# A change to a kernel

A Trainium2 kernel in raw Bass. Each change is traced through the code before it is run; then its result is given, and at the end why.

## The inputs

From the reference program:

~~~python
kernel_name = 'mk_gnn_resnorm_d4_gnn_r8_c5eed4'
~~~

The reference program's inputs, by name, type and shape:

~~~text
x: float32 [6250, 256]
src: int32 [100000]
dst: int32 [100000]
edge_attr_3: float32 [100000, 3]
edge_type_16: int32 [100000]
edge_type_20: int32 [100000]
edge_type_32: int32 [100000]
edge_weight1: float32 [100000, 1]
L0_gnn_bases: float32 [8, 256, 256]
L0_gnn_w_comp: float32 [32, 8]
L1_gnn_weight: float32 [16, 256, 256]
L1_gnn_gate_weight: float32 [16, 256, 1]
L2_gnn_W: float32 [256, 256]
L2_gnn_a_src: float32 [8, 32]
L2_gnn_a_dst: float32 [8, 32]
L2_gnn_edge_W: float32 [256, 3]
L2_gnn_edge_b: float32 [256]
L2_gnn_bias: float32 [256]
L3_gnn_weight: float32 [20, 256, 256]
~~~

## The kernel

This version passes the check below. Parts that the changes do not touch are left out, as marked.

~~~python
from contextlib import ExitStack
import concourse.bass as bass
from concourse import mybir
F32 = mybir.dt.float32
F32R = mybir.dt.float32r
I32 = mybir.dt.int32
U8 = mybir.dt.uint8
BF16 = mybir.dt.bfloat16
ALU = mybir.AluOpType
ACT = mybir.ActivationFunctionType
AX = mybir.AxisListType
P = 128
D = 256
HEADS, HD = 8, 32
HROW = HEADS * (HD + 1)
GROW = HEADS + D
W2C = D + 2 * HEADS
BASES = 8
R0, R1, R3 = 32, 16, 20
BIG = 1.0e30
EPS = 1e-5
G = 8
U = 2 * G
RH = 4
RU = RH * G
FIELDS = 9
DST, SRC, T32, T16, T20, NORM, ATTR = range(7)
def build(nc, x, edges, dst_last, bases, w_compT, w1, gate1T, w2, w2T, a_src, a_dst, edge_wT,
          edge_b, bias2, w3, ident_one, out, stop=None):
    N = out.shape[0]
    NWIN = x.shape[0] // P
    NW1 = -(-N // P)
    TILES = edges.shape[0]
    STEPS = TILES + NW1 - 1
    SLOT = -(-STEPS // NW1)
    KP = -(-STEPS // RU) * RU
    KC = -(-KP // P)
    ITERS = KP // U
    RITERS = KP // RU
    QS = P // HEADS
    QM = KP // QS
    NSC = KP * HEADS
    BLK = 4
# ... lines 44 to 49 left out
    assert PAIRS + INNER == STEPS and EDGES % 8 == 0 and LEAD + TURN * NW1 >= TILES and SLOT * NW1 >= TILES + NW1 + 1
    assert all(m + k * (TILES - m) // NW1 <= min(TILES, LEAD + TURN * k) for m in range(EDGES + 1) for k in range(1, NW1 + 1))
    assert NWIN % 2 == 0 and KP + G <= KC * P and KP % QS == 0 and QM % BLK == 0 and KP < 256 * 4 and STEPS <= KP <= SLOT * NW1 and NW1 < 64
    table = nc.dram_tensor("table", (NW1 * P, R0 * D), F32).ap()
    attr_dram = nc.dram_tensor("attr_dram", (KC * P, 9, P), BF16).ap()
    place_dram = nc.dram_tensor("place_dram", (KP // G + 1, G * P), BF16).ap()
    rows_dram = nc.dram_tensor("rows_dram", (KP // G, P, G * GROW), F32).ap()
    ex_dram = nc.dram_tensor("ex_dram", (P, QM // BLK, QS, BLK * HEADS), F32).ap()
    x3_dram = nc.dram_tensor("x3_dram", (NW1 * P, D), F32).ap()
    table3 = nc.dram_tensor("table3", (NW1 * P, R3 * D), F32).ap()
    gat_table = nc.dram_tensor("gat_table", (NW1 * P, GROW), F32).ap()
    table1 = nc.dram_tensor("table1", (NW1 * P, R1 * D), F32).ap()
    step_src = nc.dram_tensor("step_src", (P, KP), F32).ap()
    step_dst = nc.dram_tensor("step_dst", (P, KP), F32).ap()
    walk_dst = nc.dram_tensor("walk_dst", (P, KP), F32).ap()
    x1_dram = nc.dram_tensor("x1_dram", (NW1 * P, D), F32).ap()
    x2_dram = nc.dram_tensor("x2_dram", (NW1 * P, D), F32).ap()
    with ExitStack() as ctx:
# ... lines 68 to 75 left out
        XF = sb("X", [P, max(NWIN * D, NW1 * GROW)])
        X = XF[:, 0:NWIN * D].rearrange("p (w c) -> p w c", c=D)
        A, A_r = sb_both("A", [P, 2 * NSC + 16])
        W, W_r = sb_both("W", [P, 2 * NSC])
        dloc = sb("dloc", [P, KP + G])
        norm = sb("norm", [P, KP + G])
        srcf, srcf_r = sb_both("srcf", [P, KP])
        type_words, type_words_r = sb_both("types", [P, 3 * KP // 4])
        types = type_words[:, :].bitcast(U8).rearrange("p (n k) -> p n k", n=3)
        idx = sb("idx", [P, KP + RU], I32)
        win = sb("win", [1, KP], U8)
        walk_win = sb("walk_win", [1, KP], U8)
        order = sb("order", [1, 64 + PAIRS], U8)
        ring, ring_r = sb_both("ring", [P, U, GROW])
# ... lines 90 to 92 left out
        enc = A[:, NSC + 64:NSC + 64 + 4 * HROW].rearrange("p (n e c) -> p n e c", n=2, e=2)
        prod = A[:, NSC + 1280:NSC + 1280 + 4 * HROW].rearrange("p (n e c) -> p n e c", n=2, e=2)
        work, work_r = sb_both("work", [P, 2048])
        ident = sb("ident", [P, P])
# ... lines 97 to 100 left out
        S = sb("S", [P, G, HEADS])
# ... lines 102 to 106 left out
        col = sb("col", [P, 8])
        ps = ctx.enter_context(nc.psum_tensor("ps", [P, 8, 512], F32))
# ... lines 109 to 124 left out
        l_table = [t[:, 0:R0 * D].rearrange("p (r o) -> p r o", r=R0) for t in (A, XF)]
# ... lines 126 to 130 left out
        l_x = [XF[:, R0 * D + u * 512:R0 * D + (u + 1) * 512].rearrange("p (w c) -> p w c", w=2) for u in range(2)]
# ... lines 132 to 135 left out
        assert BASES * 2 * OS == P and R0 * D + SLOTS * 512 <= 2 * NSC and 4 * BW + SLOTS * 512 <= 2 * NSC and R0 * D + 1024 <= NWIN * D
        assert 2 * CC == 512 and OQ == 8
        alpha = A[:, 0:NSC].rearrange("p (k h) -> p k h", h=HEADS)
# ... lines 139 to 142 left out
        def row_halves(more):
            m = more.rearrange("p (s c) -> p s c", c=GROW)
            return [ring[:, 0:G, :], ring[:, G:U, :], m[:, 0:G, :], m[:, G:U, :]]
        score_rows = row_halves(A[:, 2 * NSC - U * GROW:2 * NSC])
        CH = 4
        CHUNKS = KP // CH
        WS = 2 * R3 * D
        S_BANKS = R3 * D // 512
        s_acc = XF[:, 0:NW1 * GROW].rearrange("p (w c) -> p w c", c=GROW)
        s_rows = [ring[:, c * CH:(c + 1) * CH, :] for c in range(U // CH)]
# ... lines 153 to 156 left out
        HW_ = 2 * GROW
        s_row_high = [t.rearrange("p (s c) -> p s c", c=GROW) for t in (
            A_r[:, 2 * NSC + 16 - HW_:2 * NSC + 16], work_r[:, 1152:1152 + HW_], srcf_r[:, 0:HW_], type_words_r[:, 0:HW_])]
        s_row_low = [ring_r[:, m * 2:m * 2 + 2, :] for m in range(U // 2)]
        s_xt_high_of, s_xt_low_of = (work_r[:, at:at + 512].rearrange("p (u c n) -> p u c n", u=2, c=2) for at in (128, 640))
        s_ex = work[:, 0:4 * CH * HEADS].rearrange("p (c k h) -> p c k h", c=4, h=HEADS)
# ... lines 163 to 166 left out
        assert WS + WS // 4 <= 2 * NSC + 16 - HW_ and HW_ <= 3 * KP // 4 and 4 * CH * HEADS <= 128
        assert KP % CH == 0 and BLK == CH and WS + WS // 4 <= 2 * NSC and S_BANKS % 2 == 0
# ... lines 169 to 187 left out
        bias_row = work[:, 1568:1568 + D]
        part, rest = targets1[0:96, 0:HROW // 2].bitcast(BF16), targets1[0:96, HROW // 2:HROW // 2 + HROW]
        src_kept = A[:, 5000:5000 + KP]
        SB1 = 4
        F_LOWS = [(0, 1), (0, 3), (0, 6), (0, 9), (0, 12), (1, 4), (1, 8), (1, 10)]
        F_TICKS = (1, 2, 4, 6, 8, 9, 11, 13)
        assert TURN == 14
        BANK_TICKS = [1 + b * 15 // (R3 * D // 512) for b in range(R3 * D // 512)]
        assert 2048 + 2 * W2C <= 5000 and 1024 + 2 * W2C <= 1568
        assert 8 * 512 == R1 * D and WF + 6 * 2 * D + G * P <= 2 * NSC and WF + 4096 + 1024 <= 2 * NSC + 16
        assert NSC + 1280 + 4 * HROW <= 2 * NSC - U * GROW
        alphaT = W[:, 0:NSC]
        keyT = XF[:, 8:8 + NSC]
        key_copies = [XF[:, 16 + NSC + u * 512:16 + NSC + (u + 1) * 512] for u in range(2)]
        maxT = W[:, NSC:2 * NSC]
        penalty = XF[:, 7:8 + NSC]
        prefix = A[:, NSC + 8:2 * NSC + 8]
        span = KC * P
        scratch = R0 * D + 1024
        dl_i = XF[0:NW1, scratch:scratch + TILES].bitcast(I32)
        dl_f = XF[0:NW1, scratch + 784:scratch + 784 + TILES]
        k_f = XF[0:NW1, scratch + 1568:scratch + 1568 + span]
        below = XF[0:NW1, scratch + 1568 + span:scratch + 1568 + 2 * span]
        junk = below[:, 0:TILES]
        flat_ring = ring[:, :, :].rearrange("p s c -> p (s c)")
        rec = [XF[:, scratch + u * FIELDS * P:scratch + (u + 1) * FIELDS * P].rearrange("p (f e) -> p f e", f=FIELDS) for u in range(3)]
        wB = flat_ring[:, 512:512 + KP]
# ... lines 215 to 219 left out
        assert TILES <= 784 and scratch + 1568 + 2 * span <= NWIN * D and scratch + 3 * FIELDS * P <= NWIN * D and KP <= 832 and 4032 + P <= U * GROW
        w128_i = small[0:NW1, 0:1].bitcast(I32)
        (w128_f, first_tile, last_tile, count, inner, key, rank, first2, end2, new, ahead, distinct, first_in, lo, hi,
# ... lines 223 to 231 left out
        inner_of = XF[0:NW1, scratch:scratch + span]
        edge_of = XF[0:NW1, scratch + span:scratch + span + P]
        pair_first, pair_last, pair_of, entry_of = (XF[0:NW1, scratch + 1024 + n * PAIRS:scratch + 1024 + (n + 1) * PAIRS] for n in range(4))
        inner_place = XF[0:NW1, scratch + 1024 + 4 * PAIRS:scratch + 1024 + 4 * PAIRS + EDGES]
# ... lines 236 to 247 left out
        u_iota, u_ident, u_below, u_tile, u_recf, u_full, u_free, u_attr = (
            sem("u_" + n) for n in ("iota", "ident", "below", "tile", "recf", "full", "free", "attr"))
# ... lines 250 to 301 left out
        assert EDGES * D <= WF + 4096 and G * P + EDGES * D <= 2 * NSC and NR == 16
        v_src, v_dst, v_kept, v_idx, v_walk = (sem("v_" + n) for n in ("src", "dst", "kept", "idx", "walk"))
# ... lines 304 to 311 left out
        m_copied, m_turned, m_evac, m_below, m_exp, m_back, m_out, m_cols, m_row, m_kept = (sem("m_" + n) for n in (
            "copied", "turned", "evac", "below", "exp", "back", "out", "cols", "row", "kept"))
        QB = QM // BLK
        s_row = [sem(f"s_row{c}") for c in range(U // CH)]
        s_ex_in = [sem(f"s_ex_in{c}") for c in range(4)]
        s_exp, s_weighed, s_marked, s_done, s_added, s_ln = (sem("s_" + n) for n in ("exp", "weighed", "marked", "done", "added", "ln"))
# ... lines 318 to 341 left out
        def _(sp):
# ... lines 343 to 345 left out
            def layer0_transfers(_):
# ... lines 347 to 352 left out
                def store_block(k, w):
# ... lines 354 to 356 left out
                    for u in range(2):
                        sp.dma_start(rows[2 * k + w, u], (A, XF)[w][:, u * (R0 // 2) * D:(u + 1) * (R0 // 2) * D]).then_inc(l_t_free[w], 16)
                def store_parts(c):
                    n = min(P, KP + G - c * P)
                    here = min(P, KP - c * P)
# ... lines 362 to 384 left out
            def head_loads():
# ... lines 386 to 389 left out
                    for c in range(2):
                        load(w2ext[:, c, HEADS:HEADS + D], w2T[c * P:(c + 1) * P, :])
                        load(w2nat[:, c, :], w2[c * P:(c + 1) * P, :])
                    sp.wait_ge(z_zero, 1)
                    with nc.allow_non_contiguous_dma(reason="a few hundred words"):
                        for h in range(HEADS):
# ... lines 396 to 406 left out
            def fused_transfers(_):
# ... lines 408 to 423 left out
                sp.dma_start(walk_dst[:, 0:STEPS], dloc[:, 0:STEPS]).then_inc(v_kept, 16)
# ... lines 425 to 449 left out
            def gat_transfers(wk):
# ... lines 451 to 463 left out
                for k in range(NW1):
# ... lines 465 to 472 left out
                    sp.dma_start(gat_rows[bass.ds(at[k], 1)].squeeze(0), gat_stage[:, k % 2, 0:GROW]).then_inc(g_stored[k % 2], 16)
# ... lines 474 to 476 left out
            def spill(_):
                sp.dma_start(dloc[:, 0:KP], step_dst).then_inc(v_dst, 16)
                sp.wait_ge(v_dst, 16)
# ... lines 480 to 486 left out
                with sp.Fori(0, RITERS) as i:
                    for h in range(RH):
# ... lines 489 to 491 left out
                        sp.dma_start(rows_dram[bass.ds(i * RH + h, 1)].squeeze(0).rearrange("p (s c) -> p s c", c=GROW),
# ... lines 493 to 495 left out
            def keep_ex(_):
                for i in range(QB):
                    sp.wait_ge(m_out, i + 1)
                    sp.dma_start(ex_dram[:, i].rearrange("p q c -> p (q c)"), W[:, NSC + i * 512:NSC + (i + 1) * 512]).then_inc(m_kept, 16)
                sp.wait_ge(m_kept, 16 * QB)
            def sum_transfers(_):
# ... lines 502 to 512 left out
                def load_rows(c):
                    if c >= 4:
                        sp.wait_ge(s_done, CH * (c - 3))
                        sp.wait_ge(s_exp, c - 3)
                        sp.wait_ge(s_weighed, c - 3)
                    sp.dma_start(s_ex[:, c % 4], ex_dram[:, c % QB, c // QB, :].rearrange("p (k h) -> p k h", h=HEADS)
                                 ).then_inc(s_ex_in[c % 4], 16)
                    half = c % 2 * CH * GROW
                    sp.dma_start(s_rows[c % 4], rows_dram[c // 2, :, half:half + CH * GROW].rearrange("p (s c) -> p s c", c=GROW)
                                 ).then_inc(s_row[c % 4], 16)
# ... lines 523 to 525 left out
                for c in range(4):
                    load_rows(c)
                for b in range(S_BANKS):
                    if b >= 2:
                        sp.wait_ge(s_w_low, b - 1)
                    for c in range(2):
                        sp.dma_start(s_raw[b % 2][:, c, :].rearrange("p (r o) -> p r o", o=D),
                                     w3[2 * b:2 * b + 2, c * P:(c + 1) * P, :].rearrange("r p o -> p r o")).then_inc(s_raw_in[b % 2], 16)
                    if b == 1:
                        load_x(0)
                        load_x(1)
                    if b in (2, 3, 5, 8):
                        load_rows(4 + (2, 3, 5, 8).index(b))
                for k in range(NW1 + 2):
                    p, q = k - 1, k - 2
                    for j in range(SLOT):
                        s = k * SLOT + j
                        c = s // CH + 3
                        if s % CH == 0 and 8 <= c < CHUNKS:
                            load_rows(c)
                        if j == 10 and 0 <= p < NW1:
                            g = 2 * NW1 + p
                            sp.wait_ge(f_normed, g + 1)
                            sp.dma_start(x3_rows[bass.ds(at[p], 1)].squeeze(0), f_xs[:, g % 2, :]).then_inc(f_x_out[g % 2], 16)
                            if p + 2 < NW1:
                                load_x(p + 2)
                        if j == 11 and q >= 0:
                            store_unit(q, 0)
                        if j == 2 and q >= 1:
                            store_unit(q - 1, 1)
                store_unit(NW1 - 1, 1)
                sp.wait_ge(s_done, STEPS)
# ... lines 558 to 585 left out
        def _(pool):
            def layer0_records(_):
                pool.memset(ident[:, :], 0.0).then_inc(u_ident, 1)
                pool.wait_ge(u_ident, 1)
                pool.affine_select(out=ident[:, :], in_=ident[:, :], compare_op=ALU.not_equal, fill=1.0,
# ... lines 591 to 596 left out
                pool.iota(col[:, 7:8], [[0, 1]], base=0, channel_multiplier=1,
# ... lines 598 to 632 left out
            def clear(_):
                pool.wait_ge(m_below, 1)
                pool.memset(XF[:, 0:NW1 * GROW], 0.0)
            def weigh(_):
                def weighed(c):
                    rows_ = s_rows[c % 4][:, :, HEADS:GROW].rearrange("p k (h d) -> p k h d", d=HD)
                    pool.wait_ge(s_row[c % 4], 16 * (c // 4 + 1))
                    pool.wait_ge(s_ex_in[c % 4], 16 * (c // 4 + 1))
                    pool.tensor_tensor(rows_, rows_, s_ex[:, c % 4].unsqueeze(3).to_broadcast([P, CH, HEADS, HD]), ALU.mult).then_inc(s_weighed, 1)
# ... lines 642 to 646 left out
                for c in range(CHUNKS):
                    if c + 1 < CHUNKS:
# ... lines 649 to 654 left out
        def _(dve):
            done = [0]
            def ch(ins):
                ins.then_inc(dve_done, 1)
                done[0] += 1
                dve.wait_ge(dve_done, done[0])
            def steps_of_windows(t):
                def spread(out_, value):
                    ch(dve.tensor_scalar(out_, ident[0:NW1, 0:NW1], value, None, ALU.mult))
                def total(out_, rows_, weight=None):
                    if weight is not None:
                        ch(dve.tensor_tensor(product, weight, rows_, ALU.mult))
                        rows_ = product
                    ch(dve.tensor_reduce(out_, rows_, AX.X, ALU.add))
# ... lines 669 to 681 left out
                if t == 8:
                    ch(dve.tensor_scalar(window, w128_f, 1.0 / P, None, ALU.mult))
# ... lines 684 to 690 left out
                if t == 10:
                    ch(dve.tensor_tensor(new, last_tile, first_tile, ALU.not_equal))
                    ch(dve.tensor_tensor(new, new, is_first, ALU.max))
                    ch(dve.tensor_scalar(tmp, is_last, -1.0, 1.0, ALU.mult, ALU.add))
                    ch(dve.tensor_tensor(new, new, tmp, ALU.mult))
                if t == 11:
                    ch(dve.scalar_tensor_tensor(key, inner, 64.0, window, ALU.mult, ALU.add))
                    spread(diag_key, key)
                    spread(diag_inner, inner)
                if t == 12:
# ... lines 701 to 703 left out
                    ch(dve.tensor_scalar(window_rows, ones_rows, window, None, ALU.mult))
                    dve.sem_inc(u_keys, 1)
                if t == 24:
                    dve.wait_ge(u_full, 1)
                    ch(dve.tensor_scalar(before_it, key_row, key, 0.0, ALU.is_lt, ALU.add, accum_out=rank))
# ... lines 709 to 720 left out
                if t == 28:
                    ch(dve.tensor_scalar(below, k_f, first2, None, ALU.is_ge))
                    ch(dve.scalar_tensor_tensor(below, k_f, end2, below, ALU.is_lt, ALU.mult))
# ... lines 724 to 728 left out
                if t == 30:
                    ch(dve.tensor_scalar(inner_of, k_f, lo, None, ALU.is_ge))
                    ch(dve.scalar_tensor_tensor(inner_of, k_f, hi, inner_of, ALU.is_lt, ALU.mult))
                if t == 31:
                    ch(dve.scalar_tensor_tensor(tmp, ahead, 1.0, new, ALU.add, ALU.mult))
# ... lines 734 to 736 left out
                if t == 32:
                    ch(dve.scalar_tensor_tensor(at_first, window, -1.0, ahead, ALU.add, ALU.add))
                    ch(dve.scalar_tensor_tensor(at_last, at_first, 2.0, new, ALU.add, ALU.mult))
# ... lines 740 to 746 left out
                if t == 34:
                    ch(dve.tensor_scalar(entry_of, pair_first, ahead1, None, ALU.mult))
                    ch(dve.scalar_tensor_tensor(entry_of, pair_last, ahead, entry_of, ALU.mult, ALU.add))
                    ch(dve.tensor_tensor(inner_place, inner_of[:, 0:EDGES], k_f[:, 0:EDGES], ALU.mult))
                    ch(dve.tensor_tensor(entry_of[:, EDGES:PAIRS], entry_of[:, EDGES:PAIRS], inner_place, ALU.add))
                    dve.sem_inc(u_below, 1)
                half = span // 2
                if t in (42, 45):
                    c = (t - 42) // 3
                    n = min(half, KP - c * half)
                    dve.wait_ge(u_full, 2 + c)
                    ch(dve.tensor_copy(wB[:, c * half:c * half + n], ps[:, 0, 0:n]))
                    dve.sem_inc(u_free, 1)
                if t == 48:
                    dve.wait_ge(u_full, 4)
                    ch(dve.tensor_copy(dloc[:, PAIRS:COL + half], ps[:, 0, EDGES:half]))
                    dve.sem_inc(u_free, 1)
                if t == 53:
                    dve.wait_ge(u_full, 5)
                    ch(dve.tensor_copy(dloc[:, COL + half:STEPS], ps[:, 0, 0:TILES - half]))
                    dve.sem_inc(u_free, 1)
                if t == 57:
                    dve.wait_ge(u_full, 6)
                    ch(dve.tensor_copy(dloc[:, 0:PAIRS], ps[:, 0, 0:PAIRS]))
                    ch(dve.tensor_copy(order[0:1, 64:64 + PAIRS], ps[0:1, 0, P:P + PAIRS]))
                    ch(dve.tensor_scalar(select, ps[0:EDGES, 0, P:P + PAIRS], col[0:EDGES, 7:8], None, ALU.is_equal))
                if t == 58:
# ... lines 774 to 776 left out
                    ch(dve.tensor_scalar(tile_row, tiles[:, :, 1], float(P), None, ALU.mult))
                    ch(dve.tensor_tensor(tile_f, tiles[:, :, 0], step_f, ALU.add))
                    ch(dve.tensor_scalar(step_tile, tile_f, float(TILES - 1), None, ALU.min))
                if t == 59:
# ... lines 781 to 785 left out
                    ch(dve.tensor_copy(walk_win[0:1, 0:STEPS], dloc[0:1, 0:STEPS]))
            def records_of_walk(c, j):
# ... lines 788 to 795 left out
                if j == 9:
                    dve.wait_ge(u_full, len(U_EARLY) + 1 + 2 * c)
                    ch(dve.scalar_tensor_tensor(dloc[:, there], dloc[:, there], -float(P), ps[:, 0, skip:n], ALU.mult, ALU.add))
# ... lines 799 to 803 left out
                if j == 14:
# ... lines 805 to 807 left out
                    if c == 0:
                        ch(dve.scalar_tensor_tensor(dloc[:, 0:PAIRS], dloc[:, 0:PAIRS], -float(P), ps[:, 0, 2 * P:2 * P + PAIRS], ALU.mult, ALU.add))
# ... lines 810 to 812 left out
            def records_of_steps(c, j):
                n = min(P, KP - c * P)
# ... lines 815 to 827 left out
                if j == 9:
                    dve.wait_ge(u_full, len(U_EARLY) + 2 * KC + 1 + c)
                    ch(dve.scalar_tensor_tensor(out_[:, 0, 0:n], wB[:, here], -float(P), ps[:, 0, 0:n], ALU.mult, ALU.add))
# ... lines 831 to 840 left out
            def places_of_edges(j):
                if j == 6:
                    ch(dve.memset(idx[:, KP:KP + RU], 0.0))
                if j == 7:
                    ch(dve.scalar_tensor_tensor(idx[:, 0:TILES], srcf[:, 0:TILES], float(R0), types[:, walk0.tcol, 0:TILES], ALU.mult, ALU.add))
            def layer0(_):
# ... lines 847 to 849 left out
                ch(dve.tensor_reduce(comb_place, ident[:, :].rearrange("p (g o) -> p o g", o=OS), AX.X, ALU.add))
                dve.tensor_tensor(comb_raw.rearrange("p (r o) -> p r o", o=OS), comb_row.unsqueeze(2).to_broadcast([P, R0, OS]),
                                  comb_place.unsqueeze(1).to_broadcast([P, R0, OS]), ALU.mult).then_inc(c_made, 1)
# ... lines 853 to 917 left out
            def normalise_row(g):
# ... lines 919 to 922 left out
                dve.tensor_scalar(f_xs[:, g % 2, :], f_xin[:, g % 2, :], moments[:, g % 2, 0:1], moments[:, g % 2, 3:4],
                                  ALU.subtract, ALU.mult).then_inc(f_normed, 1)
            def fused_steps(wk, acc_, marks_, banks, rows, dst):
                def mark(n):
                    c = column(n)
                    return dve.tensor_scalar(marks_[:, n % G, :], iota[:, :], dst[:, c:c + 1], norm[:, c:c + 1], ALU.is_equal,
                                             ALU.mult).then_inc(wk.onehot_ready, 1)
# ... lines 930 to 953 left out
            def fused(wk):
                ch(dve.memset(X[:, :, :], 0.0))
# ... lines 956 to 969 left out
                def rows(k, j):
# ... lines 971 to 975 left out
                    row_norm(wk, 0, p, j, X)
# ... lines 977 to 982 left out
                fused_steps(wk, X, f_marks, SB, rows, dloc)
                dve.wait_ge(f_xt_ready, NW1)
            def gat(wk):
                dve.scalar_tensor_tensor(idx[:, 0:TILES], srcf[:, 0:TILES], float(wk.rels), types[:, wk.tcol, 0:TILES], ALU.mult, ALU.add).then_inc(v_idx, 1)
# ... lines 987 to 989 left out
                ch(dve.memset(X[:, :, :], 0.0))
# ... lines 991 to 1000 left out
                def rows(k, j):
# ... lines 1002 to 1006 left out
                    row_norm(wk, 1, p, j, X)
# ... lines 1008 to 1013 left out
                fused_steps(wk, X, e_marks, SB1, rows, dloc)
                dve.wait_ge(g_xt, NW1)
            def last(wk):
                dve.wait_ge(v_walk, 16)
                ch(dve.memset(A[:, 0:NWIN * D], 0.0))
                def rows(k, j):
# ... lines 1020 to 1024 left out
                    if j == 7:
                        at = register_of(order, p, NW1 - 1)
                        dve.wait_ge(f_ln, 3 * g + 3)
                        dve.tensor_scalar(last_acc[:, bass.ds(at, 1), :].squeeze(1), f_xin[:, g % 2, :], moments[:, g % 2, 0:1], moments[:, g % 2, 3:4],
                                          ALU.subtract, ALU.mult).then_inc(f_normed, 1)
                fused_steps(wk, last_acc, last_marks, SB1, rows, srcf)
                dve.wait_ge(f_normed, 4 * NW1)
            def heads():
# ... lines 1033 to 1040 left out
                for c in range(2):
                    dve.wait_ge(z_ps, c + 1)
                    ch(dve.tensor_copy(w2ext[:, c, 0:HEADS], ps[:, 7, 16 * c:16 * c + HEADS]))
                    ch(dve.tensor_copy(w2ext[:, c, HEADS + D:W2C], ps[:, 7, 16 * c + HEADS:16 * c + 2 * HEADS]))
                dve.sem_inc(g_moved, 1)
            def scores(_):
                dve.wait_ge(v_src, 16)
                ch(dve.tensor_copy(idx[:, 0:KP], src_kept))
                for h in range(RH):
                    dve.tensor_copy(ix[:, h, :], idx[:, h * G:(h + 1) * G]).then_inc(gs_ready, 1)
                ch(dve.memset(attrT[:, :, :], 0.0))
                for j in range(3):
                    ch(dve.memset(attrT[32 * j:32 * j + 10, :, :], 1.0))
                dve.sem_inc(a_ones, 1)
                dve.sem_inc(a_prod, 2)
                dve.sem_inc(a_red, 2)
                dve.sem_inc(a_alpha, 1)
                dv = dloc[:, 0:KP].rearrange("p (q m) -> p q m", q=QS)
                dve.wait_ge(v_dst, 16)
                for i in range(QB):
                    if i >= 2:
                        dve.wait_ge(m_turned, i - 1)
                    for b in range(BLK):
                        key = key_copies[i % 2][:, b * P:(b + 1) * P].rearrange("p (q h) -> p q h", h=HEADS)
                        ins = dve.tensor_copy(key, dv[:, :, i * BLK + b:i * BLK + b + 1].to_broadcast([P, QS, HEADS]))
                    ins.then_inc(m_copied, 1)
                targets = [onehot[:, :, :].rearrange("p k e -> p (k e)"), targets1[:, :]]
                def breaks():
                    dve.wait_ge(m_evac, QB)
                    ch(dve.tensor_copy(col[:, 1:2], keyT[:, 0:1]))
                    ch(dve.tensor_copy(col[:, 2:3], keyT[:, NSC - 1:NSC]))
                    ch(dve.tensor_tensor(penalty[:, 1:NSC], keyT[:, 1:NSC], keyT[:, 0:NSC - 1], ALU.not_equal))
                    ch(dve.tensor_scalar(penalty[:, 1:NSC], penalty[:, 1:NSC], -BIG, None, ALU.mult))
                    ch(dve.tensor_reduce(col[:, 0:1], penalty[:, 1:NSC], AX.X, ALU.min))
                    ch(dve.memset(penalty[:, 0:1], -BIG))
                def target_matrices(i, h):
                    dve.wait_ge(a_attr[h % 2], i * (64 * RH // 2) + (h // 2 * 64 + 64))
                    dve.tensor_scalar(targets[h % 2], place[:, h % 2, :], col[:, 7:8], None, ALU.is_equal).then_inc(a_targets, 1)
                target_matrices(0, 0)
                breaks()
                with dve.Fori(0, RITERS) as i:
                    for h in range(RH):
                        def reduce_pair(n, q):
                            dve.wait_ge(a_prod, n + 3)
                            if q == 0:
                                dve.wait_ge(a_alpha, i * RH + (h + 1))
                            dve.tensor_reduce(S[:, 2 * q:2 * q + 2, :], prod[:, q % 2].rearrange("p e (h d) -> p e h d", d=HD + 1),
                                              AX.X, ALU.add).then_inc(a_red, 1)
                        for q in range(4):
# ... lines 1090 to 1093 left out
                            dve.tensor_tensor(prod[:, q % 2], enc[:, q % 2], ps[:, 4 + 2 * (q % 2):6 + 2 * (q % 2), 0:HROW],
                                              ALU.mult).then_inc(a_prod, 1)
# ... lines 1096 to 1102 left out
                        dve.tensor_tensor(alpha[:, bass.ds(i * RU + h * G, G), :], S[:, :, :],
                                          score_rows[h][:, :, 0:HEADS], ALU.add).then_inc(a_alpha, 1)
# ... lines 1105 to 1107 left out
            def softmax(_):
                av = A[:, 0:NSC].rearrange("p (q m h) -> p q m h", q=QS, h=HEADS)
                for i in range(QB):
                    u = i % 2
                    if i >= 2:
                        dve.wait_ge(m_turned, QB + i - 1)
                    for b in range(BLK):
                        dst = work[:, u * 512 + b * P:u * 512 + (b + 1) * P].rearrange("p (q h) -> p q h", h=HEADS)
                        ins = dve.scalar_tensor_tensor(dst, av[:, :, i * BLK + b, :], 0.2, av[:, :, i * BLK + b, :], ALU.mult, ALU.max)
                    ins.then_inc(m_copied, 1)
                dve.scalar_tensor_tensor(idx[:, 0:TILES], srcf[:, 0:TILES], float(walk3.rels), types[:, walk3.tcol, 0:TILES],
                                         ALU.mult, ALU.add).then_inc(v_idx, 1)
                dve.wait_ge(m_evac, 2 * QB)
                ch(dve.tensor_tensor_scan(prefix, penalty[:, 0:NSC], alphaT, -BIG, ALU.add, ALU.max))
                ch(dve.tensor_copy(col[:, 3:4], prefix[:, NSC - 1:NSC]))
                dve.sem_inc(m_cols, 1)
                dve.wait_ge(m_row, 1)
                ch(dve.tensor_copy(rowv(0, 4), ps[0:1, 0, 0:4 * P]))
                whole, fk, lk, tail, link, nlink, pen_q, car = (rowv(n, 1) for n in range(8))
                H8 = HEADS
                ch(dve.memset(link, 0.0))
                ch(dve.tensor_tensor(link[:, H8:P], fk[:, H8:P], lk[:, 0:P - H8], ALU.is_equal))
                ch(dve.tensor_scalar(link, link, -1.0, BIG, ALU.add, ALU.mult))
                ch(dve.memset(nlink, -BIG))
# ... lines 1132 to 1135 left out
                def carries(lnk, ends, rev, out_row):
                    ch(dve.tensor_tensor(pen_q, lnk, whole, ALU.add))
                    for src_, dst_ in ((pen_q, a_hq), (ends, b_hq)):
                        v = src_.rearrange(by_head, h=HEADS)
                        v = v[:, :, ::-1] if rev else v
                        ch(dve.tensor_copy(dst_.rearrange(hq, h=HEADS), v))
                    ch(dve.tensor_tensor_scan(c_hq, a_hq, b_hq, -BIG, ALU.add, ALU.max))
                    ch(dve.memset(out_row, -BIG))
                    o = out_row.rearrange(by_head, h=HEADS)
                    cv = c_hq.rearrange(hq, h=HEADS)
                    if rev:
                        ch(dve.tensor_copy(o[:, :, 0:QS - 1], cv[:, :, 0:QS - 1][:, :, ::-1]))
                    else:
                        ch(dve.tensor_copy(o[:, :, 1:QS], cv[:, :, 0:QS - 1]))
# ... lines 1150 to 1152 left out
                ch(dve.tensor_copy(col[:, 4:7], ps[:, 1, 0:3]))
                ch(dve.tensor_copy(penalty[:, 0:1], col[:, 4:5]))
                ch(dve.tensor_copy(penalty[:, NSC:NSC + 1], col[:, 5:6]))
                ch(dve.tensor_tensor_scan(prefix, penalty[:, 0:NSC], alphaT, col[:, 6:7], ALU.add, ALU.max))
                ch(dve.tensor_tensor_scan(maxT[:, ::-1], penalty[:, 1:NSC + 1][:, ::-1], prefix[:, ::-1], -BIG, ALU.add, ALU.max))
                ch(dve.tensor_copy(col[:, 3:4], maxT[:, 0:1]))
# ... lines 1159 to 1164 left out
                ch(dve.tensor_copy(col[:, 6:7], ps[:, 1, 0:1]))
                ch(dve.tensor_tensor_scan(maxT[:, ::-1], penalty[:, 1:NSC + 1][:, ::-1], prefix[:, ::-1], col[:, 6:7], ALU.add, ALU.max))
# ... lines 1167 to 1171 left out
                for i in range(QB):
                    if i + 2 < QB:
# ... lines 1174 to 1176 left out
                    dve.tensor_copy(W[:, NSC + i * 512:NSC + (i + 1) * 512].rearrange("p (q b h) -> p b q h", q=QS, h=HEADS),
                                    ps[:, 2 + i % 2, :].rearrange("p (b q h) -> p b q h", b=BLK, h=HEADS)).then_inc(m_out, 1)
                dve.wait_ge(m_out, QB)
            def attention_sum(_):
                def mark(c):
                    dve.tensor_tensor(s_marks[:, c % 2 * CH:(c % 2 + 1) * CH, :], s_iota.unsqueeze(1).to_broadcast([P, CH, P]),
                                      dloc[:, c * CH:(c + 1) * CH].unsqueeze(2).to_broadcast([P, CH, P]), ALU.is_equal).then_inc(s_marked, 1)
# ... lines 1184 to 1187 left out
                def residual(p, j):
# ... lines 1189 to 1192 left out
                    if j == 0:
                        dve.wait_ge(s_added, min(STEPS, SLOT * (p + 1)))
                        window_of[0] = register_of(order, p, NW1 - 1)
                        dve.tensor_scalar(inverse, s_acc[:, bass.ds(window_of[0], 1), 0:HEADS].squeeze(1), 1e-10, None, ALU.max).then_inc(s_ln, 1)
# ... lines 1197 to 1199 left out
                    if j == 2:
# ... lines 1201 to 1204 left out
                        dve.tensor_tensor(heads_of, s_acc[:, bass.ds(window_of[0], 1), HEADS:GROW].squeeze(1).rearrange("p (h d) -> p h d", d=HD),
                                          inverse.unsqueeze(2).to_broadcast([P, HEADS, HD]), ALU.mult).then_inc(s_ln, 1)
# ... lines 1207 to 1225 left out
                for k in range(NW1 + 1):
                    p = k - 1
                    for j in range(SLOT):
                        s = k * SLOT + j
                        if s < STEPS:
                            c = s // CH
                            if s + 1 < STEPS:
                                window_next = register_of(win, s + 1, NW1 - 1)
                            dve.wait_ge(s_done, s + 1)
# ... lines 1235 to 1237 left out
                            dve.tensor_tensor(a, a, ps[:, s % SB, 0:GROW], ALU.add).then_inc(s_added, 1)
                            window = window_next
                            if s % CH == CH - 1 and c + 2 < CHUNKS:
# ... lines 1241 to 1256 left out
        def _(act):
            def layer0_copies(_):
                act.wait_ge(c_made, 1)
                act.activation(comb_high, comb_raw, ACT.Copy).then_inc(c_high, 1)
                act.wait_ge(loaded, seen[0])
                for c in range(2):
                    for h in range(2):
                        for s in range(2):
                            act.activation(b_high_parts[:, c, h, s], raw_turned[:, c, h, s], ACT.Copy).then_inc(b_split_high, 1)
                def high_x(k):
# ... lines 1267 to 1269 left out
                    act.activation(l_xt_high[k % 2], ps[:, 0, :].rearrange("p (c n) -> p c n", c=2), ACT.Copy).then_inc(x_high, 1)
                def high_xb(k, q):
# ... lines 1272 to 1275 left out
                    act.activation(l_high[m % SLOTS], ps[:, 1 + m % 2, :].rearrange("p (h n) -> p h n", h=2), ACT.Copy).then_inc(xb_high, 1)
                def to_table(t):
# ... lines 1278 to 1281 left out
                    act.activation(table_place(t, 0), comb_bank(t, 0).rearrange("p (h r o) -> p h r o", h=2, o=OS), ACT.Copy).then_inc(l_act, 1)
# ... lines 1283 to 1295 left out
            def fused_copies(wk):
                for b in range(8):
                    bank = slice(b * 512, (b + 1) * 512)
                    act.wait_ge(f_raw_in[b % 2], 32 * (b // 2 + 1))
                    act.activation(f_high[:, :, bank], f_raw[b % 2], ACT.Copy).then_inc(f_w_high, 1)
# ... lines 1301 to 1303 left out
                def evacuate_bank(q, b):
# ... lines 1305 to 1311 left out
                    for i in range(2):
                        ins = act.activation(f_unit[v][:, (b % 4) * 512 + i * D:(b % 4) * 512 + (i + 1) * D], bank[:, i * D:(i + 1) * D],
                                             ACT.Copy, scale=gate[:, q % 2, 2 * b + i:2 * b + i + 1])
# ... lines 1315 to 1330 left out
            def gat_copies(wk):
                for p in range(NW1):
                    _, (at,) = nc.values_load_multi_w_load_instructions(
                        order[0:1, p:p + 1], engines=[act.engine], min_val=0, max_val=NW1 - 1,
                        skip_runtime_bounds_check_because="the order is a permutation of the windows")
                    deviation(NW1 + p)
                    act.wait_ge(g_out, p + 1)
                    if p >= 2:
                        act.wait_ge(g_stored[p % 2], 16 * (p // 2))
                    bank = ps[:, SB1 + 1 + p % 2, :]
                    row = hbuf[:, bass.ds(at, 1), :].squeeze(1).rearrange("p (h d) -> p h d", d=HD + 1)
                    act.activation(gat_stage[:, p % 2, :], bank[:, 0:W2C], ACT.Copy).then_inc(g_row, 1)
                    act.activation(row[:, :, 0:HD], bank[:, HEADS:HEADS + D].rearrange("p (h d) -> p h d", d=HD), ACT.Copy).then_inc(g_hbuf, 1)
                    act.activation(row[:, :, HD:HD + 1], bank[:, HEADS + D:W2C].unsqueeze(2), ACT.Copy).then_inc(g_hbuf, 1)
                act.wait_ge(g_hbuf, 2 * NW1)
            def scores(_):
                for i in range(QB):
                    act.wait_ge(m_turned, i + 1)
                    act.activation(keyT[:, i * 512:(i + 1) * 512], ps[:, 6 + i % 2, :], ACT.Copy).then_inc(m_evac, 1)
                act.sem_inc(a_relu, 2)
                for h in range(RH):
                    act.sem_inc(a_spill[h], 16)
                with act.Fori(0, ITERS) as i:
                    for q in range(G):
                        n, e = i * G + q, q % 2
                        act.wait_ge(a_encps, n + 1)
                        act.wait_ge(a_prod, n + 1)
                        act.activation(enc[:, e], ps[:, 2 * e:2 * e + 2, 0:HROW], ACT.Relu).then_inc(a_relu, 1)
            def softmax(_):
                for i in range(QB):
                    act.wait_ge(m_turned, QB + i + 1)
                    act.activation(W[:, i * 512:(i + 1) * 512], ps[:, 2 * (i % 2), :], ACT.Copy).then_inc(m_evac, 1)
                for i in range(QB):
# ... lines 1364 to 1366 left out
                    act.activation(work[:, i % 2 * 512:(i % 2 + 1) * 512], W[:, i * 512:(i + 1) * 512], ACT.Exp).then_inc(m_exp, 1)
            def sum_copies(_):
                def exps(c):
                    act.wait_ge(s_row[c % 4], 16 * (c // 4 + 1))
                    act.wait_ge(s_ex_in[c % 4], 16 * (c // 4 + 1))
                    act.activation(s_rows[c % 4][:, :, 0:HEADS], s_ex[:, c % 4], ACT.Copy).then_inc(s_exp, 1)
                def row_high(m):
                    act.wait_ge(s_exp, m // 2 + 1)
                    act.wait_ge(s_weighed, m // 2 + 1)
                    if m >= 4:
                        act.wait_ge(s_done, 2 * (m - 4) + 2)
                    act.activation(s_row_high[m % 4], ring[:, m % 8 * 2:m % 8 * 2 + 2, :], ACT.Copy).then_inc(s_split_high, 1)
                def high(b):
                    bank = slice(b * 512, (b + 1) * 512)
                    act.wait_ge(s_raw_in[b % 2], 32 * (b // 2 + 1))
                    act.activation(s_high[:, :, bank], s_raw[b % 2], ACT.Copy).then_inc(s_w_high, 1)
                def evacuate_bank(q, b):
                    v, n = b // (S_BANKS // 2), b % (S_BANKS // 2)
                    if n == 0 and q >= 1:
                        act.wait_ge(s_unit_free[v], 16 * q)
                    act.wait_ge(s_bank_full, S_BANKS * q + b + 1)
                    act.activation(s_unit[v][:, n * 512:(n + 1) * 512], ps[:, SB + 1 + (S_BANKS * q + b) % SBANKS, :], ACT.Copy).then_inc(s_bank_free, 1)
                for c in range(2):
# ... lines 1390 to 1392 left out
                for k in range(NW1 + 2):
                    p, q = k - 1, k - 2
                    for j in range(SLOT):
                        s = k * SLOT + j
                        if s % CH == 1 and s // CH + 2 < CHUNKS:
                            exps(s // CH + 2)
# ... lines 1399 to 1412 left out
        def _(pe):
            def setup_item(t, n):
                early = len(U_EARLY)
                half = span // 2
# ... lines 1417 to 1420 left out
                if n in (1, 2):
                    pe.wait_ge(u_below, 1)
                    ins = pe.matmul(ps[:, 0, 0:half], window_rows, below[:, (n - 1) * half:n * half], start=True, stop=True)
                if n in (3, 4):
                    ins = pe.matmul(ps[:, 0, 0:half], window_rows, inner_of[:, (n - 3) * half:(n - 2) * half], start=True, stop=True)
# ... lines 1426 to 1435 left out
                if early <= n < early + 2 * KC:
                    c, late = (n - early) // 2, (n - early) % 2
                    if late == 0:
                        pe.wait_ge(u_recf, c + 1)
                        for f in range(4):
                            ins = pe.transpose(ps[:, 0, f * P:(f + 1) * P], recf[c % 2][:, f, :], ident[:, :])
                    else:
                        pe.transpose(ps[:, 0, 0:P], recf[c % 2][:, 4, :], ident[:, :])
                        ins = pe.transpose(ps[:, 0, P:2 * P], rec[c % 3][:, NORM, :], ident[:, :])
# ... lines 1445 to 1447 left out
                if n >= early + 2 * KC:
                    g = n - early - KC
                    pe.wait_ge(u_recf, g + 1)
                    for f in range(2):
                        ins = pe.transpose(ps[:, 0, f * P:(f + 1) * P], recf[g % 2][:, f, :], ident[:, :])
                ins.then_inc(u_full, 1)
            def layer0_products(_):
                def turn_x(k, t):
# ... lines 1456 to 1460 left out
                    for c in range(2):
                        for w in range(2):
                            ins = pe.transpose(ps[:, 0, (2 * c + w) * P:(2 * c + w + 1) * P], l_x[k % 2][:, w, c * P:(c + 1) * P], ident[:, :])
# ... lines 1464 to 1530 left out
            def fused_products(wk):
                def turn_row(p):
# ... lines 1533 to 1535 left out
                    for c in range(2):
                        ins = pe.transpose(ps[:, SB, c * P:(c + 1) * P], f_xs[:, p % 2, c * P:(c + 1) * P], ident[:, :])
# ... lines 1538 to 1574 left out
            def gat_products(wk):
# ... lines 1576 to 1582 left out
                def turn_row(p):
# ... lines 1584 to 1587 left out
                    for c in range(2):
                        ins = pe.transpose(ps[:, SB1, c * P:(c + 1) * P], f_xs[:, g % 2, c * P:(c + 1) * P], ident[:, :])
# ... lines 1590 to 1606 left out
                        g = LEAD + k * TURN + j
                        if g < TILES:
                            steps(wk, g, e_marks, SB1, entries)
                        if k == 0 and j == 8:
                            head_vectors()
                        if p >= 0 and j == 9:
                            turn_row(p)
                        if p >= 0 and j == 13:
                            out_row(p)
            def scores(_):
                for i in range(QB):
                    pe.wait_ge(m_copied, i + 1)
                    if i >= 2:
                        pe.wait_ge(m_evac, i - 1)
                    for b in range(BLK):
                        ins = pe.transpose(ps[:, 6 + i % 2, b * P:(b + 1) * P], key_copies[i % 2][:, b * P:(b + 1) * P], ident[:, :])
                    ins.then_inc(m_turned, 1)
                pe.wait_ge(m_evac, QB)
                pe.sem_inc(a_hd, G)
                targets = [onehot, targets1[:, :].rearrange("p (k e) -> p k e", e=P)]
                with pe.Fori(0, RITERS) as i:
                    for h in range(RH):
                        _, regs = nc.values_load_multi_w_load_instructions(
                            win[0:1, bass.ds(i * RU + h * G, G)], engines=[pe.engine], min_val=0, max_val=NWIN - 1,
                            skip_runtime_bounds_check_because="a step's window counts windows that have begun, at most all of them")
                        pe.wait_ge(a_attr[h % 2], i * (64 * RH // 2) + (h // 2 * 64 + 64))
                        for q in range(4):
                            n, e = i * (2 * G) + (h * 4 + q), q % 2
# ... lines 1635 to 1647 left out
            def softmax(_):
                for i in range(QB):
                    u = i % 2
                    pe.wait_ge(m_copied, QB + i + 1)
                    if i >= 2:
                        pe.wait_ge(m_evac, QB + i - 1)
                    for b in range(BLK):
                        ins = pe.transpose(ps[:, 2 * u, b * P:(b + 1) * P], work[:, u * 512 + b * P:u * 512 + (b + 1) * P], ident[:, :])
                    ins.then_inc(m_turned, 1)
                one = ident[0:1, 0:1]
                for r in range(2):
                    pe.wait_ge(m_cols, 2 * r + 1)
                    for n in ((0, 1, 2, 3) if r == 0 else (3,)):
                        k = n if r == 0 else 0
                        ins = pe.transpose(ps[0:1, 0, k * P:(k + 1) * P], col[:, n:n + 1], ident[:, :])
# ... lines 1663 to 1667 left out
                for i in range(QB):
# ... lines 1669 to 1671 left out
                    for b in range(BLK):
                        ins = pe.transpose(ps[:, 2 + i % 2, b * P:(b + 1) * P], work[:, i % 2 * 512 + b * P:i % 2 * 512 + (b + 1) * P], ident[:, :])
                    ins.then_inc(m_back, 1)
            def sum_products(_):
                def step(s):
                    c = s // CH
                    if s % CH == 0:
# ... lines 1679 to 1685 left out
                    pe.matmul(ps[:, s % SB, 0:GROW], s_marks[:, s % (2 * CH), :], s_row_high[m % 4][:, s % 2, :], start=True, stop=False)
                    pe.matmul(ps[:, s % SB, 0:GROW], s_marks[:, s % (2 * CH), :], s_row_low[m % 8][:, s % 2, :],
                              start=False, stop=True).then_inc(s_done, 1)
                def turn_row(p):
# ... lines 1690 to 1693 left out
                    for c in range(2):
                        ins = pe.transpose(ps[:, SB, c * P:(c + 1) * P], f_xs[:, g % 2, c * P:(c + 1) * P], ident[:, :])
# ... lines 1696 to 1705 left out
                for k in range(NW1 + 2):
                    p, q = k - 1, k - 2
                    for j in range(SLOT):
                        s = k * SLOT + j
# ... lines 1710 to 1722 left out
def kernel(**inputs):
# ... lines 1724 to 1737 left out
    arrays = {
# ... lines 1739 to 1744 left out
        "w3": v["L3_gnn_weight"], "ident_one": np.ones((1, HEADS, 1), np.float32),
# ... lines 1746 to 1752 left out
~~~

## The check

Each version is built for the chip and then run in the instruction-level simulator with its race detector on. The run must end, and the outputs must be finite and agree with the reference within bounds. A version can fail by a data race, a semaphore race, a deadlock, NaN or inf, wrong values, a read of memory that it has not written, or a refusal by the build. The simulator fills memory that was never written with NaN and refuses most reads of bytes that still belong to an earlier tile.

## Change 1, to the kernel above

~~~diff
--- before.py
+++ after.py
@@ -197,7 +197,6 @@
         assert 8 * 512 == R1 * D and WF + 6 * 2 * D + G * P <= 2 * NSC and WF + 4096 + 1024 <= 2 * NSC + 16
         assert NSC + 1280 + 4 * HROW <= 2 * NSC - U * GROW
         alphaT = W[:, 0:NSC]
-        keyT = XF[:, 8:8 + NSC]
         key_copies = [XF[:, 16 + NSC + u * 512:16 + NSC + (u + 1) * 512] for u in range(2)]
         maxT = W[:, NSC:2 * NSC]
         penalty = XF[:, 7:8 + NSC]
@@ -1055,24 +1054,18 @@
                 dve.sem_inc(a_prod, 2)
                 dve.sem_inc(a_red, 2)
                 dve.sem_inc(a_alpha, 1)
-                dv = dloc[:, 0:KP].rearrange("p (q m) -> p q m", q=QS)
-                dve.wait_ge(v_dst, 16)
-                for i in range(QB):
-                    if i >= 2:
-                        dve.wait_ge(m_turned, i - 1)
-                    for b in range(BLK):
-                        key = key_copies[i % 2][:, b * P:(b + 1) * P].rearrange("p (q h) -> p q h", h=HEADS)
-                        ins = dve.tensor_copy(key, dv[:, :, i * BLK + b:i * BLK + b + 1].to_broadcast([P, QS, HEADS]))
-                    ins.then_inc(m_copied, 1)
                 targets = [onehot[:, :, :].rearrange("p k e -> p (k e)"), targets1[:, :]]
                 def breaks():
-                    dve.wait_ge(m_evac, QB)
-                    ch(dve.tensor_copy(col[:, 1:2], keyT[:, 0:1]))
-                    ch(dve.tensor_copy(col[:, 2:3], keyT[:, NSC - 1:NSC]))
-                    ch(dve.tensor_tensor(penalty[:, 1:NSC], keyT[:, 1:NSC], keyT[:, 0:NSC - 1], ALU.not_equal))
-                    ch(dve.tensor_scalar(penalty[:, 1:NSC], penalty[:, 1:NSC], -BIG, None, ALU.mult))
-                    ch(dve.tensor_reduce(col[:, 0:1], penalty[:, 1:NSC], AX.X, ALU.min))
-                    ch(dve.memset(penalty[:, 0:1], -BIG))
+                    for i in range(QB):
+                        keys = ps[:, 4 + i % 4, :]
+                        dve.wait_ge(m_turned, i + 1)
+                        if i == 0:
+                            dve.tensor_copy(col[:, 1:2], keys[:, 0:1])
+                        else:
+                            dve.tensor_tensor(penalty[:, i * 512:i * 512 + 1], keys[:, 0:1], ps[:, 4 + (i - 1) % 4, 511:512], ALU.not_equal)
+                        if i == QB - 1:
+                            dve.tensor_copy(col[:, 2:3], keys[:, 511:512])
+                        dve.tensor_tensor(penalty[:, i * 512 + 1:(i + 1) * 512], keys[:, 1:512], keys[:, 0:511], ALU.not_equal).then_inc(m_evac, 1)
                 def target_matrices(i, h):
                     dve.wait_ge(a_attr[h % 2], i * (64 * RH // 2) + (h // 2 * 64 + 64))
                     dve.tensor_scalar(targets[h % 2], place[:, h % 2, :], col[:, 7:8], None, ALU.is_equal).then_inc(a_targets, 1)
@@ -1117,6 +1110,8 @@
                     ins.then_inc(m_copied, 1)
                 dve.scalar_tensor_tensor(idx[:, 0:TILES], srcf[:, 0:TILES], float(walk3.rels), types[:, walk3.tcol, 0:TILES],
                                          ALU.mult, ALU.add).then_inc(v_idx, 1)
+                ch(dve.tensor_reduce(col[:, 0:1], penalty[:, 1:NSC], AX.X, ALU.min))
+                ch(dve.memset(penalty[:, 0:1], -BIG))
                 dve.wait_ge(m_evac, 2 * QB)
                 ch(dve.tensor_tensor_scan(prefix, penalty[:, 0:NSC], alphaT, -BIG, ALU.add, ALU.max))
                 ch(dve.tensor_copy(col[:, 3:4], prefix[:, NSC - 1:NSC]))
@@ -1344,9 +1339,17 @@
                     act.activation(row[:, :, HD:HD + 1], bank[:, HEADS + D:W2C].unsqueeze(2), ACT.Copy).then_inc(g_hbuf, 1)
                 act.wait_ge(g_hbuf, 2 * NW1)
             def scores(_):
+                dv = dloc[:, 0:KP].rearrange("p (q m) -> p q m", q=QS)
+                act.wait_ge(v_dst, 16)
                 for i in range(QB):
-                    act.wait_ge(m_turned, i + 1)
-                    act.activation(keyT[:, i * 512:(i + 1) * 512], ps[:, 6 + i % 2, :], ACT.Copy).then_inc(m_evac, 1)
+                    if i >= 2:
+                        act.wait_ge(m_turned, i - 1)
+                    for b in range(BLK):
+                        key = key_copies[i % 2][:, b * P:(b + 1) * P].rearrange("p (q h) -> p q h", h=HEADS)
+                        ins = act.activation(key, dv[:, :, i * BLK + b:i * BLK + b + 1].to_broadcast([P, QS, HEADS]), ACT.Copy)
+                    ins.then_inc(m_copied, 1)
+                act.wait_ge(m_evac, QB)
+                act.activation(penalty[:, 1:NSC], penalty[:, 1:NSC], ACT.Copy, scale=-BIG)
                 act.sem_inc(a_relu, 2)
                 for h in range(RH):
                     act.sem_inc(a_spill[h], 16)
@@ -1616,10 +1619,10 @@
             def scores(_):
                 for i in range(QB):
                     pe.wait_ge(m_copied, i + 1)
-                    if i >= 2:
-                        pe.wait_ge(m_evac, i - 1)
+                    if i >= 4:
+                        pe.wait_ge(m_evac, i - 2)
                     for b in range(BLK):
-                        ins = pe.transpose(ps[:, 6 + i % 2, b * P:(b + 1) * P], key_copies[i % 2][:, b * P:(b + 1) * P], ident[:, :])
+                        ins = pe.transpose(ps[:, 4 + i % 4, b * P:(b + 1) * P], key_copies[i % 2][:, b * P:(b + 1) * P], ident[:, :])
                     ins.then_inc(m_turned, 1)
                 pe.wait_ge(m_evac, QB)
                 pe.sem_inc(a_hd, G)
~~~

### Trace

1. Hunks in order.
   - `keyT`, a view of XF columns 8 to 8+NSC, is dropped.
   - In DVE `scores`, the key copies and the v_dst wait go. `breaks` now compares keys straight out of PSUM banks 4 to 7, writes `penalty` and `col` 1 and 2, and increments m_evac.
   - In DVE `softmax`, the min reduction into `col[:, 0:1]` and the memset of `penalty[:, 0:1]` arrive.
   - In ACT `scores`, the key copies (m_copied), a wait on m_evac and an in-place scaling of `penalty` arrive. The evacuation goes.
   - In PE `scores`, the transposes rotate over banks 4 to 7, and the m_evac wait starts at i = 4.

2. Removed name. The printed uses of `keyT` were the old `breaks` and the old ACT evacuation, and both are gone. `penalty[:, 1:]` starts at XF column 8, where `keyT` lay. `key_copies` start at column 16+NSC, past the end of `penalty` at 8+NSC, so the new writes do not meet the key copies.

3. Index coverage. QS = 128/8 = 16, QM = KP/16, QB = KP/64, so QB*512 = 8*KP = NSC.
   - Trip 0 writes `penalty` 1 to 511 and `col` 1.
   - Trip 1 writes element 512 from `keys[:, 0:1]` against bank 4 column 511, then 513 to 1023.
   - The last trip ends at NSC-1 and writes `col` 2.
   
   Every element from 1 to NSC-1 is written once, and the intended relation is key t against key t-1, as before.

4. Can PE overwrite a bank that DVE still needs? At i = 4 PE waits for m_evac 2, so compares 0 and 1 are done; bank 4 held block 0, read by compare 0 and by trip 1's single-column compare. At i = 5 it waits for 3, and block 1 is last read in trip 2. In general block i-4 is last read in trip i-3, and m_evac ≥ i-2 covers trips 0 to i-3. The increment is on the trip's last DVE instruction, and the Trainium skill gives VectorE as a strict FIFO queue. During compare i, PE can reach at most block i+2, whose bank differs from those of i and i-1. No bank conflict arises.

5. m_copied. ACT fills `key_copies[i % 2]` after m_turned ≥ i-1 for i ≥ 2, so the transposes of block i-2 are done. The source `dloc` is guarded by `act.wait_ge(v_dst, 16)`, moved with the copies. The increment sits on the fourth copy, later in the same queue. In softmax DVE increments m_copied again, but DVE has by then passed m_turned ≥ QB in `breaks`, which implies all QB ACT increments. The count is unambiguous.

6. m_evac changes producer: DVE for 1 to QB, ACT for QB+1 to 2*QB. ACT waits for QB before its own increments, so the two sets are ordered. The softmax waits of QB+i-1 and 2*QB keep their meaning.

7. Is the ACT scaling of `penalty` ordered against the DVE reads in softmax? It carries no increment. The following `act.sem_inc(a_relu, 2)` does not prove completion. The later Relu instructions do raise a_relu on completion, on the same in-order ACT queue, and DVE multiplies `enc` that Relu wrote. The DVE wait on a_relu falls in left-out lines, so this order is not shown in full, though the RAW on `enc` needs it. The reverse direction, DVE writes before ACT scaling, is closed by `act.wait_ge(m_evac, QB)`. The values are 1 → -1e30 and 0 → -0, both finite.

8. Is there a cycle? DVE runs `target_matrices(0, 0)` first, which waits for a_attr[0] ≥ 64. m_evac now needs DVE to pass that line, while PE's `sem_inc(a_hd, G)` and ACT's a_relu and a_spill credits need m_evac. A cycle requires the first attribute load to wait for one of these credits. The loading lines are left out, so nothing is found.

9. Who used banks 4 and 5 before? In `gat`, bank 4 (SB1) takes turned rows and banks 5 and 6 the output rows that ACT reads. ACT waits for g_hbuf 2*NW1 before its key copies, which PE awaits through m_copied, so banks 5 and 6 are free. DVE ends `gat` on g_xt NW1; PE's matching wait is left out, but its output product consumes that same evacuated row. No fault is visible.

10. Are the new compare operands legal? `keys = ps[:, 4 + i % 4, :]` is PSUM. The instruction `dve.tensor_tensor(penalty[...], keys[:, 1:512], keys[:, 0:511], ALU.not_equal)` takes both tensor inputs from PSUM. So does the single-column form, with `keys[:, 0:1]` and `ps[:, 4 + (i - 1) % 4, 511:512]`. The Trainium skill's PSUM page says a VectorE instruction may take at most one tensor input from PSUM, and that the chip reads the second as zeros without an error. Neither operand is a pointer scalar, so that exemption does not apply. The old compare read both from `keyT` in SBUF. The DVE multiplication with `enc` and the addition in `attention_sum` have one PSUM input each.

11. Consequence if such an instruction is let through and modelled as on the chip: each key is compared with 0, so every nonzero destination becomes a break. Segment maxima then shrink to single entries, each exponential becomes about 1, and attention weights come out finite but wrong. If the build applies the hardware rule, it stops there.

12. Remaining operands. `ACT.Copy` with a broadcast SBUF input and an fp32 SBUF output is an ordinary form. ACT and DVE may both touch the memories they use here. The reduction over `penalty` moved after the scaling, before `m_cols` rises, so PE's transposes of `col` still follow it.

13. Weighing. The synchronisation of the new rotation closes. The double PSUM operand occurs in every trip, on every schedule, and breaks a stated operand rule. It is met first when the instruction is built, with wrong values as the fallback if the build is silent. The forecast is a refusal by the build.

Verdict before the run: the build refuses it (chance of passing: 14 in 100).

### Result

The version was refused by the build.

~~~text
AssertionError: tensor_tensor: in0 and in1 cannot both be in PSUM; an instruction reads at most one non-scalar input from PSUM (copy one to SBUF first)
  line 1249, in _: run(dve, {"fused": fused, "layer0": layer0, "gat": gat, "last": last,
  line 329, in run: parts[name](what)
  line 1073, in scores: breaks()
  line 1068, in breaks: dve.tensor_tensor(penalty[:, i * 512 + 1:(i + 1) * 512], keys[:, 1:512], keys[:, 0:511], ALU.not_equal).then_inc(m_evac, 1)
~~~

## Trying a fix

Step 10 found this. Line 1068 is the first trip's wide compare, whose in0 `keys[:, 1:512]` and in1 `keys[:, 0:511]` are both PSUM; the single-column compare repeats the slip. A repair needs previous keys in SBUF: the result's own slots in `penalty` can hold them.

~~~diff
--- before.py
+++ after.py
@@ -1062,9 +1062,10 @@
                         if i == 0:
                             dve.tensor_copy(col[:, 1:2], keys[:, 0:1])
-                        else:
-                            dve.tensor_tensor(penalty[:, i * 512:i * 512 + 1], keys[:, 0:1], ps[:, 4 + (i - 1) % 4, 511:512], ALU.not_equal)
                         if i == QB - 1:
                             dve.tensor_copy(col[:, 2:3], keys[:, 511:512])
-                        dve.tensor_tensor(penalty[:, i * 512 + 1:(i + 1) * 512], keys[:, 1:512], keys[:, 0:511], ALU.not_equal).then_inc(m_evac, 1)
+                        ch(dve.tensor_copy(penalty[:, i * 512 + 1:(i + 1) * 512 + 1], keys))
+                        first = 1 if i == 0 else 0
+                        own = penalty[:, i * 512 + first:(i + 1) * 512]
+                        dve.tensor_tensor(own, keys[:, first:512], own, ALU.not_equal).then_inc(m_evac, 1)
                 def target_matrices(i, h):
                     dve.wait_ge(a_attr[h % 2], i * (64 * RH // 2) + (h // 2 * 64 + 64))
~~~

Each compare now has one PSUM input, and `ch` orders the copy before it. A copy also supplies the next trip's first element; the last one ends in `penalty[:, NSC]`, inside the view and short of `key_copies`, and softmax rewrites it. The `m_evac` counts stay. The remaining risks were hidden by the refusal: the unseen wait behind the ACT scaling, and the attribute wait ahead of `breaks`, which could close a cycle. Passing remains likely. Chance of passing: 77 in 100.

The patched version passed the check.

The pass shows that the patch cures the fault, with no race or deadlock found in the rest of the change; it was not run on a chip. ACT's key copies, the scaling and the four banks stay. What goes is comparing PSUM with PSUM: each trip adds a DVE copy and a wait for it. The repair did not have to put the previous keys in SBUF: as the message says, copying either input there meets the rule. Since no trip now reads the previous bank, PE's `m_evac` wait could likely be one lower; no run tested that.

## Why change 1 failed

The deciding rule limits a VectorE instruction to one non-scalar input from PSUM; the message gives it, and the Trainium skill's PSUM page states the same limit. Before the change, ACT's evacuation placed every key in `keyT`, so both inputs of the old compare lay in SBUF. Dropping that copy removed the protection. The single-column compare breaks the rule too, but is first issued on trip 1, which the build did not reach.

On a chip. The build refuses this version, so no program exists and nothing reaches a chip.

The trace in hindsight. Step 10 decided it: it names both compares and the limit, and step 13 takes the refusal as met first. One bound in step 4 is false: it says that during compare i PE can reach at most block i+2, but the `m_evac` wait starts at i = 4, so during compare 0 PE can reach block 3. Its conclusion stands, since block 3 goes to bank 7 and compare 0 reads only bank 4. For i ≥ 1, `m_evac` is i while compare i runs, so the bound holds.

The refusal settled only the operand rule. The patched version then ran the bank rotation, the moved key copies and the scaling on ACT, and neither a race nor a deadlock was reported. That agrees with steps 5 and 6 and bears on the questions that steps 7 to 9 left to lines not printed, though the lines themselves stay unseen. The read of the previous bank, which step 4 also weighs, is gone from the patched version and was never run. Nor were the values forecast in step 11.

To carry over. When a change lets a VectorE instruction read PSUM banks directly, for example by removing a PSUM-to-SBUF copy, check that at most one of its tensor inputs is in PSUM. Pointer scalars do not count.
